# Prologue reordering in the fused linear-attention and FFN kernel: weight splitting, scale computation, FFN weight preparation and the first LN tiles

A Trainium2 kernel in raw Bass, reviewed for correctness before it was run.

## The reference

~~~python
import numpy as np
import jax
import jax.numpy as jnp
def _softmax(x, axis=-1):
    return jax.nn.softmax(x, axis=axis)
def _gelu(x):
    return jax.nn.gelu(x, approximate=True)
def _silu(x):
    return jax.nn.silu(x)
def _sigmoid(x):
    return jax.nn.sigmoid(x)
def _layernorm(x, axis=-1, eps=1e-05):
    m = jnp.mean(x, axis=axis, keepdims=True)
    v = jnp.var(x, axis=axis, keepdims=True)
    return (x - m) / jnp.sqrt(v + eps)
def _scatter_add(tgt, idx, src, axis=0):
    return tgt.at[idx].add(src)
def _segment_sum(src, seg, n):
    return jax.ops.segment_sum(src, seg, n)
kernel_name = 'mk_seq_preln_d1_jaxref_r2_7df2fe'
def setup_inputs(seed: int=0):
    np.random.seed(seed)
    _w = jnp.asarray
    def _L0_attn_setup():
        import jax, jax.numpy as jnp
        import numpy as np
        from jax import lax
        N_EMBD = 512
        N_HEAD = 16
        HEAD_DIM = N_EMBD // N_HEAD
        EPS = 1e-06
        B, T = (4, 1024)
        def _feature_map(x):
            return jax.nn.elu(x) + 1.0
        key = jax.random.key(seed)
        ks = jax.random.split(key, 5)
        scale = 1.0 / np.sqrt(N_EMBD)
        return {'x': jax.random.normal(ks[0], (B, T, N_EMBD), jnp.float32), 'W_attn': jax.random.normal(ks[1], (N_EMBD, 3 * N_EMBD), jnp.float32) * scale, 'b_attn': jax.random.normal(ks[2], (3 * N_EMBD,), jnp.float32) * 0.01, 'W_proj': jax.random.normal(ks[3], (N_EMBD, N_EMBD), jnp.float32) * scale, 'b_proj': jax.random.normal(ks[4], (N_EMBD,), jnp.float32) * 0.01}
    _L0_attn_in = _L0_attn_setup()
    def _L0_ffn_setup():
        import jax, jax.numpy as jnp
        import numpy as np
        FP8_MAX = 448.0
        SCALE = 1.0
        _FP8_DTYPE = getattr(jnp, 'float8_e4m3fn', jnp.float16)
        def quantize_e4m3(t, scale):
            return jnp.clip(t / scale, -FP8_MAX, FP8_MAX).astype(_FP8_DTYPE)
        key = jax.random.key(seed)
        kx, kw = jax.random.split(key)
        B, N, C, F = (8, 2048, 512, 512)
        x = jax.random.normal(kx, (B, N, C), dtype=jnp.float32)
        weight = jax.random.normal(kw, (F, C), dtype=jnp.float32) * 0.02
        bias = jnp.zeros((F,), dtype=jnp.float32)
        return {'x': x, 'weight': weight, 'bias': bias}
    _L0_ffn_in = _L0_ffn_setup()
    _d = {'L0_attn_x': _L0_attn_in['x'], 'L0_attn_W_attn': _L0_attn_in['W_attn'], 'L0_attn_b_attn': _L0_attn_in['b_attn'], 'L0_attn_W_proj': _L0_attn_in['W_proj'], 'L0_attn_b_proj': _L0_attn_in['b_proj'], 'L0_ffn_weight': _L0_ffn_in['weight'], 'L0_ffn_bias': _L0_ffn_in['bias']}
    _x0 = _d['L0_attn_x']
    _d['L0_attn_x'] = jax.random.normal(jax.random.fold_in(jax.random.key(seed), 1), (8, 1024, 512), dtype=_x0.dtype)
    del _x0
    return _d
def reference(L0_attn_x, L0_attn_W_attn, L0_attn_b_attn, L0_attn_W_proj, L0_attn_b_proj, L0_ffn_weight, L0_ffn_bias):
    def _L0_attn_ref(x, W_attn, b_attn, W_proj, b_proj):
        import jax, jax.numpy as jnp
        import numpy as np
        from jax import lax
        N_EMBD = 512
        N_HEAD = 16
        HEAD_DIM = N_EMBD // N_HEAD
        EPS = 1e-06
        B, T = (4, 1024)
        def _feature_map(x):
            return jax.nn.elu(x) + 1.0
        Bb, Tt, C = x.shape
        qkv = x @ W_attn + b_attn
        q, k, v = jnp.split(qkv, 3, axis=-1)
        def to_heads(t):
            return t.reshape(Bb, Tt, N_HEAD, HEAD_DIM).transpose(1, 0, 2, 3)
        q = _feature_map(to_heads(q))
        k = _feature_map(to_heads(k))
        v = to_heads(v)
        def step(carry, inp):
            kv, ksum = carry
            qt, kt, vt = inp
            kv = kv + kt[..., :, None] * vt[..., None, :]
            ksum = ksum + kt
            num = jnp.einsum('bhi,bhij->bhj', qt, kv)
            den = jnp.einsum('bhi,bhi->bh', qt, ksum)[..., None] + EPS
            return ((kv, ksum), num / den)
        init = (jnp.zeros((Bb, N_HEAD, HEAD_DIM, HEAD_DIM), x.dtype), jnp.zeros((Bb, N_HEAD, HEAD_DIM), x.dtype))
        _, y = lax.scan(step, init, (q, k, v))
        y = y.transpose(1, 0, 2, 3).reshape(Bb, Tt, C)
        return y @ W_proj + b_proj
    def _L0_ffn_ref(x, weight, bias):
        import jax, jax.numpy as jnp
        import numpy as np
        FP8_MAX = 448.0
        SCALE = 1.0
        _FP8_DTYPE = getattr(jnp, 'float8_e4m3fn', jnp.float16)
        def quantize_e4m3(t, scale):
            return jnp.clip(t / scale, -FP8_MAX, FP8_MAX).astype(_FP8_DTYPE)
        B, N, C = x.shape
        x2d = x.reshape(B * N, C)
        x_mat = quantize_e4m3(x2d, SCALE).astype(jnp.float16)
        w_mat = quantize_e4m3(weight, SCALE).astype(jnp.float16)
        out2d = (x_mat @ w_mat.T).astype(jnp.float32) * (SCALE * SCALE)
        out2d = out2d + bias
        return out2d.reshape(B, N, -1)
    x = L0_attn_x
    x = x + _L0_attn_ref(_layernorm(x, axis=-1), L0_attn_W_attn, L0_attn_b_attn, L0_attn_W_proj, L0_attn_b_proj)
    x = x + _L0_ffn_ref(_layernorm(x, axis=-1), L0_ffn_weight, L0_ffn_bias)
    return x
_drawn_inputs = setup_inputs
def setup_inputs(seed=0):
    import zlib
    import numpy as np
    out = dict(_drawn_inputs(seed))
    spreads = {'L0_ffn_bias': (0.0, 0.1)}
    factors = {'L0_attn_b_attn': 4.521, 'L0_attn_b_proj': 4.684}
    for name, (base, spread) in spreads.items():
        noise = np.random.default_rng([zlib.crc32(name.encode()), seed]).standard_normal(out[name].shape)
        drawn = base * np.exp(spread * noise) if base else spread * noise
        out[name] = jnp.asarray(drawn.astype(out[name].dtype))
    for name, factor in factors.items():
        out[name] = (out[name] * factor).astype(out[name].dtype)
    return out
~~~

## The kernel before

This version passed the check below.

~~~python
from contextlib import ExitStack
import concourse.bass as bass
from concourse import mybir
ALU = mybir.AluOpType
ACT = mybir.ActivationFunctionType
AX = mybir.AxisListType
F32 = mybir.dt.float32
F32R = mybir.dt.float32r
F16 = mybir.dt.float16
BF16 = mybir.dt.bfloat16
F8 = mybir.dt.float8e4
I32 = mybir.dt.int32
D = 512
B = 8
T = 1024
P = 128
NT = B * T // P
NB = NT // 4
PER = T // P
LN_EPS = 1e-5
DEN_EPS = 1e-6
NX = 14
NR = 3
MASK_DVE = 1
class Queues:
    ENGINES = ("pe", "act", "dve", "pool", "sp")
    def __init__(self):
        self.ops = {e: [] for e in self.ENGINES}
        self.count = {e: 0 for e in self.ENGINES}
    def do(self, eng, fn, *waits, tick=True):
        self.ops[eng].append((waits, fn, tick and (eng, 1)))
        if tick:
            self.count[eng] += 1
            return eng, self.count[eng]
        return None
    def dma(self, eng, fn, name, value, *waits):
        self.ops[eng].append((waits, fn, (name, 16)))
        return name, value
    def run(self, eng, e, sems):
        seen = {}
        for waits, fn, tick in self.ops[eng]:
            for name, value in waits:
                if seen.get(name, 0) < value:
                    e.wait_ge(sems[name], value)
                    seen[name] = value
            ins = fn(e)
            if tick:
                ins.then_inc(sems[tick[0]], tick[1])
def build(nc, x_d, wa_d, ba_d, wp_d, bp_d, wf_d, bf_d, out_d):
    ctx = ExitStack()
    with ctx:
        def sb(name, shape, dt):
            return ctx.enter_context(nc.sbuf_tensor(name, shape, dt))
        def psum(name):
            return ctx.enter_context(nc.psum_tensor(name, [P, 512], F32))
        xs = sb("xs", [P, NX, D], F32)
        xn = sb("xn", [P, 2, D], F32)
        xnhl = sb("xnhl", [P, 4, 2, D], F16)
        xt = sb("xt", [P, 8, D], F16)
        qkv = [sb(f"qkv{i}", [P, 12, D], F32) for i in range(2)]
        ktok = sb("ktok", [P, 2, D], F32)
        rel = sb("rel", [P, 2, D], F32)
        sm = sb("sm", [P, 4, D], F32)
        state = sb("state", [P, 2, D], F32)
        cum = sb("cum", [P, 2, D], F32)
        carry = sb("carry", [P, 4], F32)
        qch = sb("qch", [P, D], F32R)
        qcl = sb("qcl", [P, D], F32R)
        rden = [sb(f"rden{i}", [P, 4, D], F32) for i in range(2)]
        y = sb("y", [P, D], F32)
        yh = sb("yh", [P, 2, D], F16)
        yl = sb("yl", [P, 2, D], F16)
        x2 = sb("x2", [P, 2, D], F32)
        x28 = sb("x28", [P, D], F8)
        x2b = sb("x2b", [P, 2, D], BF16)
        x2t = sb("x2t", [P, 2, 4, P], BF16)
        o16 = sb("o16", [P, 2, D], F16)
        wh = sb("wh", [P, 4, 3 * D], F16)
        wl = sb("wl", [P, 4, 3 * D], F16)
        wph = sb("wph", [P, 4, D], F16)
        wpl = sb("wpl", [P, 4, D], F16)
        wft = sb("wft", [P, 4, D], BF16)
        causal = sb("causal", [P, P], BF16)
        blk = sb("blk", [P, P], F32)
        blkr = sb("blkr", [P, P], F32R)
        ident = sb("ident", [P, P], F32)
        bqk = sb("bqk", [P, 8], F32)
        bv = sb("bv", [P, D], F32)
        bp = sb("bp", [P, D], F32)
        bf = sb("bf", [P, D], F32)
        half = sb("half", [P, 1], F32)
        st1 = sb("st1", [P, 4, 12], F32)
        st2 = sb("st2", [P, 4, 12], F32)
        wm = sb("wm", [P, 26], F32)
        R = [psum(f"R{i}") for i in range(NR)]
        S = [psum(f"S{i}") for i in range(4)]
        Y = psum("Y")
        xth, xtl = xt[:, 0:4, :], xt[:, 4:8, :]
        UP_W, UP_P = wm[:, 5:6], wm[:, 12:13]
        UN_W, UN_V, UN_P = wm[:, 4:5], wm[:, 19:20], wm[:, 24:25]
        q = Queues()
        do = q.do
        dma_sems = ["wa0", "wa1", "wa2", "wa3", "wp", "wf", "bias", "xt0", "xt1", "xt2", "xt3", "x2t0", "x2t1"] + [f"xi{i}" for i in range(NX)] + [f"xo{i}" for i in range(NX)]
        sems = {n: ctx.enter_context(nc.semaphore(f"s_{n}")) for n in [*Queues.ENGINES, *dma_sems]}
        tok = {}
        ring = {"n": 0, "free": [()] * NR}
        def take():
            r = ring["n"] % NR
            ring["n"] += 1
            return r, ring["free"][r]
        def give(r, *tokens):
            ring["free"][r] = tokens
        def group(r, frees, mms, *waits):
            last = None
            for i, (o, a, b, start, stop) in enumerate(mms):
                last = do("pe", lambda e, o=o, a=a, b=b, s=start, t=stop: e.matmul(
                    o, a, b, start=s, stop=t, skip_group_check=True),
                    *(waits if i == 0 else ()), *(frees if i == 0 else ()), tick=i == len(mms) - 1)
            return last
        def transposes(bank, frees, ins, *waits):
            last = None
            for i, a in enumerate(ins):
                last = do("pe", lambda e, a=a, i=i: e.transpose(bank[:, i * P:(i + 1) * P], a, ident[:, :]),
                          *(waits if i == 0 else ()), *(frees if i == 0 else ()), tick=i == len(ins) - 1)
            return last
        def four(t):
            return t.rearrange("p (g m) -> p g m", g=4)
        def over(t):
            return t.unsqueeze(1).broadcast_to([P, 4, P])
        def load_x(m):
            i = m % NX
            waits = (tok["store", m - NX],) if m >= NX else (tok["wpl"],) if m >= NX - 4 else ()
            tok["load", m] = q.dma("sp", lambda e: e.dma_start(xs[:, i, :], x_d[m * P:(m + 1) * P, :]),
                                   f"xi{i}", 16 * (m // NX + 1), *waits)
        raw = qkv[1][:, :, :].rearrange("p a n -> p (a n)").rearrange("p (k n) -> p k n", k=4)
        raw_p = xs[:, NX - 4:NX, :]
        x32 = sm
        for m in range(4):
            load_x(m)
        for k in range(4):
            tok["wa", k] = q.dma("sp", lambda e, k=k: e.dma_start(raw[:, k, :], wa_d[k * P:(k + 1) * P, :]),
                                 f"wa{k}", 16)
        q.dma("act", lambda e: e.dma_start(bqk[:, :], ba_d[0:2 * D].rearrange("(i p) -> p i", p=P),
                                           allow_slow_non_contiguous=True), "bias", 16)
        q.dma("act", lambda e: e.dma_start(bp[:, :], bp_d.partition_broadcast(P)), "bias", 32)
        q.dma("act", lambda e: e.dma_start(bv[:, :], ba_d[2 * D:3 * D].partition_broadcast(P)), "bias", 48)
        tok["bias"] = q.dma("act", lambda e: e.dma_start(bf[:, :], bf_d.partition_broadcast(P)), "bias", 64)
        tok["wf"] = q.dma("sp", lambda e: e.dma_start(rden[1][:, :, :], wf_d.rearrange("(k p) n -> p k n", p=P)),
                          "wf", 16)
        for m in range(4, 10):
            load_x(m)
        tok["wp"] = q.dma("sp", lambda e: e.dma_start(raw_p, wp_d.rearrange("(k p) n -> p k n", p=P)),
                          "wp", 16)
        z = do("pool", lambda e: e.memset(ident[:, :], 0.0))
        tok["ident"] = do("pool", lambda e: e.affine_select(
            out=ident[:, :], in_=ident[:, :], compare_op=ALU.not_equal, fill=1.0, base=0,
            pattern=[[-1, P]], channel_multiplier=1), z)
        z = do("pool", lambda e: e.memset(causal[:, :], 1.0))
        tok["causal"] = do("pool", lambda e: e.affine_select(
            out=causal[:, :], in_=causal[:, :], compare_op=ALU.is_ge, fill=0.0, base=0,
            pattern=[[1, P]], channel_multiplier=-1), z)
        z = do("pool", lambda e: e.memset(blk[:, :], 0.0))
        for h in range(4):
            z = do("pool", lambda e, h=h: e.memset(blk[32 * h:32 * h + 32, 32 * h:32 * h + 32], 1.0), z)
        tok["blk"] = z
        tok["zeros"] = do("pool", lambda e: e.memset(state[:, :, :], 0.0), z)
        tok["blkr"] = do("act", lambda e: e.activation(blkr[:, :], blk[:, :], ACT.Copy), z)
        tok["half"] = do("pool", lambda e: e.memset(half[:, :], -0.5), z)
        def norm(src, dst, st, key, n, ready, reuse):
            row = st[:, n % 4, :]
            free = (tok[key, n - 4],) if n >= 4 else ()
            a = do("dve", lambda e: e.bn_stats(row[:, 0:6], src), ready, *free)
            a = do("dve", lambda e: e.bn_aggr(row[:, 6:8], row[:, 0:6]), a)
            do("dve", lambda e: e.tensor_scalar(row[:, 8:9], row[:, 6:7], -1.0, None, ALU.mult), a, tick=False)
            a = do("dve", lambda e: e.tensor_scalar(row[:, 9:10], row[:, 7:8], LN_EPS, None, ALU.add))
            a = do("pool", lambda e: e.tensor_tensor(row[:, 10:11], row[:, 9:10], half[:, :], ALU.pow), a, tok["half"])
            tok[key, n] = do("pool", lambda e: e.tensor_scalar(
                dst, src, row[:, 8:9], row[:, 10:11], ALU.add, ALU.mult), a, *reuse)
        def ln1(m):
            i = m % NX
            reuse = () if m < 2 else (tok["t1", m - 2],) if m < 6 else (tok["xnl", m - 2],)
            norm(xs[:, i, :], xn[:, m % 2, :], st1, "xn", m, tok["load", m], reuse)
        def ln1_parts(m):
            hi, lo = xnhl[:, m % 4, 0, :], xnhl[:, m % 4, 1, :]
            reuse = (tok["xt", m - 4],) if m >= 8 else ()
            a = do("act", lambda e: e.activation(hi, xn[:, m % 2, :], ACT.Copy), tok["xn", m], *reuse)
            tok["xnl", m] = do("dve", lambda e: e.tensor_tensor(lo, xn[:, m % 2, :], hi, ALU.subtract), a, *reuse)
        def add_bp(m):
            i = m % NX
            tok["xb", m] = do("pool", lambda e: e.tensor_tensor(xs[:, i, :], xs[:, i, :], bp[:, :], ALU.add),
                              tok["xn", m], tok["bias"])
        def t1(m):
            j, t = divmod(m, 4)
            cols = slice(t * P, (t + 1) * P)
            if j:
                tok["xt", m] = q.dma("sp", lambda e: e.dma_start(
                    xt[:, :, cols], xnhl[:, t, :, :].rearrange("p a n -> p (a n)"), transpose=True),
                    f"xt{t}", 16 * j, tok["xnl", m], tok["qkv", j - 1, 8 + t])
                return
            r, free = take()
            tok["t1", m] = transposes(R[r], free, [xn[:, m % 2, k * P:(k + 1) * P] for k in range(4)],
                                      tok["xn", m], tok["ident"])
            tok["x32", m] = do("act", lambda e: e.activation(x32[:, :, cols], four(R[r][:, :]), ACT.Copy),
                               tok["t1", m])
            give(r, tok["x32", m])
        def t1_parts(m):
            cols = slice(m * P, (m + 1) * P)
            a = do("act", lambda e: e.activation(xth[:, :, cols], x32[:, :, cols], ACT.Copy), tok["x32", m])
            tok["xt", m] = do("pool", lambda e: e.tensor_tensor(xtl[:, :, cols], x32[:, :, cols], xth[:, :, cols],
                                                                ALU.subtract), a)
        def direct_q():
            banks = [(*take(), i) for i in range(3)]
            banks = [(R[r], r, free, i) for r, free, i in banks] + [(Y, None, (), 3)]
            for k in range(4):
                for bank, r, free, i in banks:
                    cols = slice(i * P, (i + 1) * P)
                    tok["qkv", 0, i] = group(r, free if k == 0 else (), [(bank[:, :], raw[:, k, cols], x32[:, k, :],
                                                                         k == 0, k == 3)],
                                             tok["wa", k], *(tok["x32", t] for t in range(4)))
            return banks
        def phi(j, i, bank, un):
            dst = qkv[j % 2]
            reuse = (tok["av", 4 * j - 5], tok["qc", j - 2, i % 4]) if j >= 2 else ()
            do("act", lambda e: e.activation(dst[:, i, :], bank[:, :], ACT.Exp, scale=un, bias=bqk[:, i:i + 1]),
               tok["qkv", j, i], tok["bias"], *reuse)
            u = tok.get("nrel", 0)
            tok["nrel"] = u + 1
            a = do("act", lambda e: e.activation(rel[:, u % 2, :], bank[:, :], ACT.Relu, scale=un,
                                                 bias=bqk[:, i:i + 1]),
                   *((tok["phi_n", u - 2],) if u >= 2 else ()))
            tok["phi", j, i] = tok["phi_n", u] = do("dve", lambda e: e.scalar_tensor_tensor(
                dst[:, i, :], dst[:, i, :], 1.0, rel[:, u % 2, :], ALU.min, ALU.add), a)
            return a
        def proj_qkv(j, i):
            dst = qkv[j % 2]
            r, free = take()
            mms = []
            last_use = (tok["av", 4 * j - 5],) if j >= 2 else ()
            if i < 8:
                cols = slice(i * P, (i + 1) * P)
                for k in range(4):
                    for a, b in ((wh, xth), (wh, xtl), (wl, xth)):
                        mms.append((R[r][:, :], a[:, k, cols], b[:, k, :], not mms, len(mms) == 11))
                tok["qkv", j, i] = group(r, free, mms, *(tok["xt", 4 * j + t] for t in range(4)), tok["w", i // 2],
                                         tok["up_w"])
                give(r, phi(j, i, R[r], UN_W))
            else:
                t = i - 8
                cols = slice(t * P, (t + 1) * P)
                for k in range(4):
                    for a, b in ((xth, wh), (xth, wl), (xtl, wh)):
                        mms.append((R[r][:, :], a[:, k, cols], b[:, k, 2 * D:], not mms, len(mms) == 11))
                tok["qkv", j, i] = group(r, free, mms, tok["xt", 4 * j + t], tok["w", 5])
                tok["v", j, t] = do("dve", lambda e: e.scalar_tensor_tensor(
                    dst[:, i, :], R[r][:, :], UN_V, bv[:, :], ALU.mult, ALU.add),
                    tok["qkv", j, i], tok["up_w"], tok["bv"], *last_use)
                give(r, tok["v", j, t])
        def denominators(j, g):
            src = qkv[j % 2]
            u = 4 * j + g
            c = cum[:, g % 2, :]
            start = 0.0 if j % 2 == 0 else carry[:, g:g + 1]
            reuse = (tok["qcl", u - 2],) if u >= 2 else ()
            a = do("dve", lambda e: e.tensor_tensor_scan(c, src[:, 4 + g, :], src[:, 4 + g, :], start,
                                                         ALU.add, ALU.bypass),
                   tok["phi", j, 4 + g], *reuse, *((tok["carry", j - 1, g],) if j % 2 else ()))
            if j % 2 == 0:
                a = tok["carry", j, g] = do("dve", lambda e: e.tensor_copy(carry[:, g:g + 1], c[:, D - 1:D]), a)
            tok["qc", j, g] = do("pool", lambda e: e.tensor_tensor(c, c, src[:, g, :], ALU.mult), a,
                                 tok["phi", j, g])
        def den_parts(j, g):
            u = 4 * j + g
            c = cum[:, g % 2, :]
            reuse = (tok["den", u - 1],) if u else ()
            a = do("act", lambda e: e.activation(qch[:, :], c, ACT.Copy), tok["qc", j, g], *reuse)
            tok["qcl", u] = do("dve", lambda e: e.tensor_tensor(qcl[:, :], c, qch[:, :].bitcast(F32), ALU.subtract),
                               a, *reuse)
        def den(j, g):
            u = 4 * j + g
            r, free = take()
            mms = [(R[r][:, :], blkr[:, :], qch[:, :], True, False), (R[r][:, :], blkr[:, :], qcl[:, :], False, True)]
            tok["den", u] = group(r, free, mms, tok["blkr"], tok["qcl", u])
            reuse = (tok["y", 4 * j - 5],) if j >= 2 else (tok["wft"],)
            tok["dene", j, g] = do("act", lambda e: e.activation(rden[j % 2][:, g, :], R[r][:, :], ACT.Copy,
                                                                 bias=DEN_EPS), tok["den", u], *reuse)
            give(r, tok["dene", j, g])
        def invert(j, g, c):
            cols = slice(c * P, (c + 1) * P)
            tok["rden", j, g, c] = do("dve", lambda e: e.reciprocal(rden[j % 2][:, g, cols], rden[j % 2][:, g, cols]),
                                      tok["dene", j, g])
        def parts(n):
            j, c = divmod(n, 4)
            return qkv[j % 2], j, c, slice(c * P, (c + 1) * P)
        def k_tokens(n):
            src, j, c, cols = parts(n)
            if n % PER == PER - 1:
                return
            free = (tok["y", n - 2],) if n >= 2 else (tok["q_direct"],)
            a = transposes(Y, free, [src[:, 4 + g, cols] for g in range(4)],
                           *(tok["phi", j, 4 + g] for g in range(4)))
            tok["ktok", n] = do("act", lambda e: e.activation(ktok[:, n % 2, :], Y[:, :], ACT.Copy), a,
                                *((tok["delta", n - 2],) if ("delta", n - 2) in tok else ()))
        def scores(n, groups):
            src, j, c, cols = parts(n)
            mm = {}
            for g in groups:
                for h in range(4):
                    rows = slice(32 * h, 32 * h + 32)
                    free = (tok["s_read", n - 1, h],) if n and g == 0 else ()
                    mm[h] = do("pe", lambda e, g=g, h=h, rows=rows: e.matmul(
                        S[h][:, g * P:(g + 1) * P], src[rows, 4 + g, cols], src[rows, g, cols],
                        start=True, stop=True),
                        tok["phi", j, g], tok["phi", j, 4 + g], *free, tick=g == 3)
            if 3 not in groups:
                return
            for h in range(4):
                reuse = (tok["av", n - 1],) if n else (tok["xt", 3], tok["qkv", 0, 3])
                if h < MASK_DVE:
                    tok["s_read", n, h] = tok["sm", n, h] = do("dve", lambda e, h=h: e.tensor_tensor(
                        four(sm[:, h, :]), four(S[h][:, :]), over(causal[:, :]), ALU.mult),
                        mm[h], tok["causal"], *reuse)
                else:
                    a = do("act", lambda e, h=h: e.activation(sm[:, h, :], S[h][:, :], ACT.Copy), mm[h], *reuse)
                    tok["s_read", n, h] = a
                    tok["sm", n, h] = do("pool", lambda e, h=h: e.affine_select(
                        out=four(sm[:, h, :]), in_=four(sm[:, h, :]), compare_op=ALU.is_ge, fill=0.0, base=0,
                        pattern=[[0, 4], [1, P]], channel_multiplier=-1), a)
        def update(n):
            src, j, c, cols = parts(n)
            if n % PER == PER - 1:
                return
            r, free = take()
            mms = [(R[r][32 * h:32 * h + 32, 32 * g:32 * g + 32], ktok[:, n % 2, at:at + 32], src[:, 8 + c, at:at + 32],
                    True, True) for g in range(4) for h in range(4) for at in [(4 * g + h) * 32]]
            tok["delta", n] = group(r, free, mms, tok["ktok", n], tok["v", j, c])
            waits = [tok["delta", n], tok["zeros"]]
            if n:
                waits.append(tok["av", n - 1])
            if n % PER:
                waits.append(tok["state", n])
            for h in range(4):
                rows = slice(32 * h, 32 * h + 32)
                fresh = R[r][rows, 0:P].rearrange("p (g m) -> p g m", g=4)
                new = four(state[rows, (n + 1) % 2, :])[:, :, rows]
                old = four(state[rows, n % 2, :])[:, :, rows]
                if n % PER == 0:
                    a = do("dve", lambda e, new=new, fresh=fresh: e.tensor_copy(new, fresh), *waits, tick=h == 3)
                else:
                    a = do("dve", lambda e, new=new, old=old, fresh=fresh: e.tensor_tensor(new, fresh, old, ALU.add),
                           *waits, tick=h == 3)
            tok["state", n + 1] = a
            give(r, a)
        def values(n):
            src, j, c, cols = parts(n)
            first = n % PER == 0
            free = [tok["y", n - 1]] if n else []
            if ("ktok", n + 1) in tok:
                free.append(tok["ktok", n + 1])
            if not first:
                for g in range(4):
                    do("pe", lambda e, g=g: e.matmul(
                        Y[:, g * P:(g + 1) * P], state[:, n % 2, g * P:(g + 1) * P], src[:, g, cols],
                        start=g == 0, stop=False, skip_group_check=True), tok["state", n], *free, tick=False)
            for g in range(4):
                for h in range(4):
                    col = (4 * g + h) * 32
                    a = do("pe", lambda e, g=g, h=h, col=col: e.matmul(
                        Y[32 * h:32 * h + 32, g * P:(g + 1) * P], src[:, 8 + c, col:col + 32],
                        sm[:, h, g * P:(g + 1) * P], start=first and g == 0, stop=True, skip_group_check=True),
                        tok["sm", n, h], tok["v", j, c], *free, tick=g == 3 and h == 3)
            tok["av", n] = a
            reuse = (tok["yl", n - 1], tok["yh", n - 1]) if n else ()
            tok["y", n] = do("dve", lambda e: e.tensor_tensor(four(y[:, :]), four(Y[:, :]),
                                                                  rden[j % 2][:, :, cols], ALU.mult),
                             a, *(tok["rden", j, g, c] for g in range(4)), *reuse)
            reuse = (tok["proj", n - 2],) if n >= 2 else ()
            tok["yh", n] = do("act", lambda e: e.activation(yh[:, n % 2, :], y[:, :], ACT.Copy), tok["y", n], *reuse)
            tok["yl", n] = do("pool", lambda e: e.tensor_tensor(
                yl[:, n % 2, :], y[:, :], yh[:, n % 2, :], ALU.subtract), tok["yh", n], *reuse)
        def proj(n):
            r, free = take()
            mms = []
            for g in range(4):
                for a, b in ((yh, wph), (yh, wpl), (yl, wph)):
                    mms.append((R[r][:, :], a[:, n % 2, g * P:(g + 1) * P], b[:, g, :], not mms, len(mms) == 11))
            tok["proj", n] = group(r, free, mms, tok["yl", n], tok["wpl"])
            x = xs[:, n % NX, :]
            a = do("dve", lambda e: e.scalar_tensor_tensor(x, R[r][:, :], UN_P, x, ALU.mult, ALU.add),
                   tok["proj", n], tok["xb", n])
            give(r, a)
            norm(x, x2[:, n % 2, :], st2, "x2", n, a, (tok["x28", n - 2] if n >= 2 else tok["wf_tmp"],))
            tok["x1b", n] = do("pool", lambda e: e.tensor_tensor(x, x, bf[:, :], ALU.add), tok["x2", n])
        def t2(n):
            i = n % 2
            if n >= NT - 2:
                r, free = take()
                a = transposes(R[r], free, [x2[:, i, k * P:(k + 1) * P] for k in range(4)], tok["x2", n])
                a = tok["x28", n] = do("act", lambda e: e.activation(x28[:, :], R[r][:, :], ACT.Copy, saturate=False),
                                       a, tok["x2b", n - 1])
                give(r, a)
                tok["x2t", n] = tok["x2b", n] = do("act", lambda e: e.activation(
                    x2t[:, i, :, :], four(x28[:, :]), ACT.Copy), a, tok["ffn", n - 2])
                return
            a = tok["x28", n] = do("act", lambda e: e.activation(x28[:, :], x2[:, i, :], ACT.Copy, saturate=False),
                                   tok["x2", n], *((tok["x2b", n - 1],) if n else ()))
            tok["x2b", n] = do("act", lambda e: e.activation(x2b[:, i, :], x28[:, :], ACT.Copy), a,
                               *((tok["x2t", n - 2],) if n >= 2 else ()))
            tok["x2t", n] = q.dma("sp", lambda e: e.dma_start(x2t[:, i, :, :], x2b[:, i, :], transpose=True),
                                  f"x2t{i}", 16 * (n // 2 + 1), tok["x2b", n],
                                  *((tok["ffn", n - 2],) if n >= 2 else ()))
        def ffn(n):
            r, free = take()
            mms = [(R[r][:, :], x2t[:, n % 2, k, :], wft[:, k, :], k == 0, k == 3) for k in range(4)]
            tok["ffn", n] = group(r, free, mms, tok["x2t", n], tok["wft"])
            a = do("act", lambda e: e.activation(o16[:, n % 2, :], R[r][:, :], ACT.Copy), tok["ffn", n],
                   *((tok["out", n - 2],) if n >= 2 else ()))
            give(r, a)
            x = xs[:, n % NX, :]
            tok["out", n] = do("dve", lambda e: e.tensor_tensor(x, o16[:, n % 2, :], x, ALU.add), a, tok["x1b", n])
            tok["store", n] = q.dma("sp", lambda e: e.dma_start(out_d[n * P:(n + 1) * P, :], x),
                                    f"xo{n % NX}", 16 * (n // NX + 1), tok["out", n])
        def pow2(dst, src, *waits):
            return do("dve", lambda e: e.tensor_scalar(dst.bitcast(I32), src.bitcast(I32), 0x7F800000, None,
                                                       ALU.bitwise_and), *waits)
        def peak(src, dst, *waits):
            return do("dve", lambda e: e.tensor_reduce(dst, src, AX.X, ALU.max, apply_absolute_value=True), *waits)
        def scale(at, top, free):
            a = do("pool", lambda e: e.partition_all_reduce(wm[:, at + 1:at + 2], wm[:, at:at + 1], P,
                                                            bass.bass_isa.ReduceOp.absmax), top, free)
            tok["pool_ready"] = do("pool", lambda e: e.memset(wm[:, at + 6:at + 7], 0.0), a)
            a = do("dve", lambda e: e.tensor_scalar(wm[:, at + 2:at + 3], wm[:, at + 1:at + 2], 2.0 ** -80, 2.0 ** 80,
                                                    ALU.max, ALU.min), a)
            a = pow2(wm[:, at + 3:at + 4], wm[:, at + 2:at + 3], a)
            a = do("dve", lambda e: e.tensor_scalar(wm[:, at + 4:at + 5], wm[:, at + 3:at + 4], 2.0 ** -13, None,
                                                    ALU.mult), a)
            return do("dve", lambda e: e.reciprocal(wm[:, at + 5:at + 6], wm[:, at + 4:at + 5]), a)
        ln1(0)
        for m in range(4):
            if m < 3:
                ln1(m + 1)
            t1(m)
        banks = direct_q()
        for k in range(4):
            a = peak(raw[:, k, :], wm[:, 20 + k:21 + k], tok["wa", k])
            if k > 0:
                t1_parts(k - 1)
        a = peak(wm[:, 20:24], wm[:, 0:1], a)
        tok["up_w"] = scale(0, a, tok["blk"])
        t1_parts(3)
        def attn_weight(i):
            cols = slice(i * 256, (i + 1) * 256)
            a = do("act", lambda e: e.activation(wh[:, :, cols], raw[:, :, cols], ACT.Copy, scale=UP_W),
                   tok["up_w"])
            tok["w", i] = do("dve", lambda e: e.scalar_tensor_tensor(
                wl[:, :, cols], raw[:, :, cols], UP_W, wh[:, :, cols], ALU.mult, ALU.subtract), a)
        def v_scale():
            a = peak(bv[:, :], wm[:, 14:15], tok["bias"], tok["up_w"])
            a = do("dve", lambda e: e.scalar_tensor_tensor(wm[:, 15:16], wm[:, 3:4], 2.0 * D, wm[:, 14:15],
                                                           ALU.mult, ALU.add), a)
            a = pow2(wm[:, 16:17], wm[:, 15:16], a)
            a = do("dve", lambda e: e.tensor_scalar(wm[:, 17:18], wm[:, 16:17], 2.0 ** -14, None, ALU.mult), a)
            a = do("dve", lambda e: e.reciprocal(wm[:, 18:19], wm[:, 17:18]), a)
            do("dve", lambda e: e.tensor_tensor(wm[:, 19:20], wm[:, 4:5], wm[:, 18:19], ALU.mult), a, tick=False)
            do("dve", lambda e: e.tensor_tensor(wm[:, 24:25], wm[:, 11:12], wm[:, 17:18], ALU.mult), a, tick=False)
            tok["bv"] = do("dve", lambda e: e.tensor_scalar(bv[:, :], bv[:, :], wm[:, 18:19], None, ALU.mult))
        def proj_scale():
            a = peak(raw_p.rearrange("p k n -> p (k n)"), wm[:, 7:8], tok["wp"])
            tok["up_p"] = scale(7, a, tok["pool_ready"])
        def proj_weight():
            a = do("act", lambda e: e.activation(wph[:, :, :], raw_p, ACT.Copy, scale=UP_P), tok["up_p"])
            tok["wpl"] = do("dve", lambda e: e.scalar_tensor_tensor(wpl[:, :, :], raw_p, UP_P, wph[:, :, :],
                                                                    ALU.mult, ALU.subtract), a)
        def ffn_weight():
            w = rden[1][:, :, :]
            lo = x2[:, 0, :].bitcast(F8).rearrange("p (k n) -> p k n", k=4)
            hi = x2[:, 1, :].bitcast(F8).rearrange("p (k n) -> p k n", k=4)
            tmp = rden[0][:, :, :]
            a = do("dve", lambda e: e.tensor_scalar(lo, w, 240.0, -240.0, ALU.min, ALU.max, saturate=False),
                   tok["wf"])
            yield
            a = do("dve", lambda e: e.tensor_scalar(tmp, w, 0.5, 224.0, ALU.mult, ALU.min))
            a = do("dve", lambda e: e.tensor_scalar(hi, tmp, -224.0, None, ALU.max, saturate=False), a)
            yield
            b = do("pool", lambda e: e.tensor_tensor(w, w, w, ALU.mult), a)
            a = do("dve", lambda e: e.scalar_tensor_tensor(tmp, hi, 2.0, lo, ALU.mult, ALU.subtract), a)
            yield
            b = do("dve", lambda e: e.tensor_scalar(w, w, 128.0 * 128.0, None, ALU.is_gt), b)
            a = do("pool", lambda e: e.tensor_tensor(tmp, tmp, w, ALU.mult), a, b)
            yield
            a = do("pool", lambda e: e.tensor_tensor(w, tmp, lo, ALU.add), a)
            tok["wf_tmp"] = a
            yield
            for k in range(4):
                r, free = take()
                b = transposes(R[r], free, [w[:, f, k * P:(k + 1) * P] for f in range(4)], a, tok["ident"])
                tok["wft"] = do("act", lambda e, r=r, k=k: e.activation(wft[:, k, :], R[r][:, :], ACT.Copy), b)
                give(r, tok["wft"])
            yield
        weight = ffn_weight()
        def direct_phi(i):
            bank, r, _, _ = banks[i]
            a = tok["q_direct"] = phi(0, i, bank, 1.0)
            if r is not None:
                give(r, a)
        attn_weight(2)
        direct_phi(0)
        next(weight)
        attn_weight(3)
        direct_phi(1)
        direct_phi(2)
        proj_qkv(0, 4)
        direct_phi(3)
        attn_weight(4)
        next(weight)
        proj_qkv(0, 5)
        attn_weight(5)
        next(weight)
        ln1(4)
        ln1(5)
        proj_qkv(0, 6)
        proj_scale()
        v_scale()
        next(weight)
        proj_qkv(0, 7)
        ln1_parts(4)
        ln1_parts(5)
        ln1(6)
        ln1(7)
        next(weight)
        attn_weight(0)
        attn_weight(1)
        for t in range(4):
            proj_qkv(0, 8 + t)
            if t == 0:
                ln1_parts(6)
                ln1_parts(7)
            t1(4 + t)
        next(weight)
        k_tokens(0)
        denominators(0, 0)
        denominators(0, 1)
        order = (0, 4, 1, 5, 2, 6, 3, 7, 8, 9, 10, 11)
        follow = {i: [] for i in range(14)}
        for g in range(4):
            i = 2 * g + 2
            follow[i + 3].append((den, g))
            for c in range(4):
                follow[i + 4 + c // 2].append((invert, g, c))
            follow[i].append((denominators, g))
            follow[i + 1].append((den_parts, g))
        def ahead_of(j, i):
            if j < NB:
                proj_qkv(j, order[i])
                run(follow[i], j)
        def run(steps, j):
            for fn, *args in steps:
                fn(j, *args)
        first = ([(den_parts, 0)],
                 [(den, 0), (denominators, 2), (den_parts, 1)],
                 [(den, 1), (denominators, 3), (den_parts, 2)],
                 [(den, 2), (den_parts, 3)],
                 [(den, 3)] + [(invert, g, 0) for g in range(4)])
        for n in range(NT + 2):
            j, c = divmod(n, 4)
            if n < NT:
                last = c == 3 and j + 2 < NB
                if n + 8 < NT:
                    ln1(n + 8)
                    add_bp(n + 8)
                now = first if n == 0 else ((),) * 5
                scores(n, (0, 1))
                run(now[0], 0)
                if c == 0 and j:
                    run(follow[12], j)
                if last:
                    t1(4 * j + 8)
                ahead_of(j + 1, 3 * c)
                if c == 0 and j:
                    run(follow[13], j)
                run(now[1], 0)
                scores(n, (2, 3))
                run(now[2], 0)
                if n + 8 < NT:
                    ln1_parts(n + 8)
                if n == 0:
                    proj_weight()
                    for m in range(8):
                        add_bp(m)
                if last:
                    t1(4 * j + 9)
                ahead_of(j + 1, 3 * c + 1)
                run(now[3], 0)
                if last:
                    t1(4 * j + 10)
            if n == NT:
                proj(NT - 1)
            if 2 <= n:
                t2(n - 2)
            if n < NT:
                update(n)
                if n + 1 < NT:
                    k_tokens(n + 1)
                if j == 0 and c:
                    for g in range(4):
                        invert(0, g, c)
                ahead_of(j + 1, 3 * c + 2)
                if last:
                    t1(4 * j + 11)
                if n + 10 < NT:
                    load_x(n + 10)
                run(now[4], 0)
                values(n)
            if 2 <= n:
                ffn(n - 2)
            if 1 <= n < NT:
                proj(n - 1)
        q.ops["sp"].append(([tok["store", n] for n in range(NT - NX, NT)], None, None))
        block = ctx.enter_context(nc.Block())
        @block.sync
        def _(e):
            last = q.ops["sp"].pop()
            q.run("sp", e, sems)
            for name, value in last[0]:
                e.wait_ge(sems[name], value)
        @block.scalar
        def _(e):
            q.run("act", e, sems)
        @block.vector
        def _(e):
            q.run("dve", e, sems)
        @block.gpsimd
        def _(e):
            q.run("pool", e, sems)
        @block.tensor
        def _(e):
            q.run("pe", e, sems)
_INS = ["L0_attn_x", "L0_attn_W_attn", "L0_attn_b_attn", "L0_attn_W_proj", "L0_attn_b_proj", "L0_ffn_weight",
        "L0_ffn_bias"]
def kernel(**inputs):
    import numpy as np
    import concourse.bacc as bacc
    from concourse.bass_utils import run_bass_kernel_spmd
    nc = bacc.Bacc("TRN2", target_bir_lowering=False, num_devices=1)
    arrays, args = {}, []
    for name in _INS:
        a = np.ascontiguousarray(inputs[name])
        if name == "L0_attn_x":
            a = a.reshape(B * T, D)
        arrays[f"in_{name}"] = a
        args.append(nc.dram_tensor(f"in_{name}", a.shape, mybir.dt.from_np(a.dtype), kind="ExternalInput").ap())
    args.append(nc.dram_tensor("out_0", (B * T, D), F32, kind="ExternalOutput").ap())
    build(nc, *args)
    r = run_bass_kernel_spmd(nc, [arrays], core_ids=[0])
    return r.results[0]["out_0"].reshape(B, T, D)
~~~

## The change

The change re-times the prologue so that each engine meets its work closer to when it is needed. The FFN weight preparation starts earlier and gains one more step, so that the Pool square overlaps other DVE work. LN of tiles 4 to 7 is interleaved with the first K projections. The last Q-weight slice and the projection-weight scale move out of the way, to just before the main loop, and the `UN_P` product moves into `proj_scale` because `v_scale` now runs first.

~~~diff
--- before.py
+++ after.py
@@ -460,13 +460,13 @@
             a = pow2(wm[:, 16:17], wm[:, 15:16], a)
             a = do("dve", lambda e: e.tensor_scalar(wm[:, 17:18], wm[:, 16:17], 2.0 ** -14, None, ALU.mult), a)
             a = do("dve", lambda e: e.reciprocal(wm[:, 18:19], wm[:, 17:18]), a)
             do("dve", lambda e: e.tensor_tensor(wm[:, 19:20], wm[:, 4:5], wm[:, 18:19], ALU.mult), a, tick=False)
-            do("dve", lambda e: e.tensor_tensor(wm[:, 24:25], wm[:, 11:12], wm[:, 17:18], ALU.mult), a, tick=False)
             tok["bv"] = do("dve", lambda e: e.tensor_scalar(bv[:, :], bv[:, :], wm[:, 18:19], None, ALU.mult))
         def proj_scale():
             a = peak(raw_p.rearrange("p k n -> p (k n)"), wm[:, 7:8], tok["wp"])
-            tok["up_p"] = scale(7, a, tok["pool_ready"])
+            a = tok["up_p"] = scale(7, a, tok["pool_ready"])
+            do("dve", lambda e: e.tensor_tensor(wm[:, 24:25], wm[:, 11:12], wm[:, 17:18], ALU.mult), a, tick=False)
         def proj_weight():
             a = do("act", lambda e: e.activation(wph[:, :, :], raw_p, ACT.Copy, scale=UP_P), tok["up_p"])
             tok["wpl"] = do("dve", lambda e: e.scalar_tensor_tensor(wpl[:, :, :], raw_p, UP_P, wph[:, :, :],
                                                                     ALU.mult, ALU.subtract), a)
@@ -481,8 +481,9 @@
             a = do("dve", lambda e: e.tensor_scalar(tmp, w, 0.5, 224.0, ALU.mult, ALU.min))
             a = do("dve", lambda e: e.tensor_scalar(hi, tmp, -224.0, None, ALU.max, saturate=False), a)
             yield
             b = do("pool", lambda e: e.tensor_tensor(w, w, w, ALU.mult), a)
+            yield
             a = do("dve", lambda e: e.scalar_tensor_tensor(tmp, hi, 2.0, lo, ALU.mult, ALU.subtract), a)
             yield
             b = do("dve", lambda e: e.tensor_scalar(w, w, 128.0 * 128.0, None, ALU.is_gt), b)
             a = do("pool", lambda e: e.tensor_tensor(tmp, tmp, w, ALU.mult), a, b)
@@ -502,34 +503,33 @@
             a = tok["q_direct"] = phi(0, i, bank, 1.0)
             if r is not None:
                 give(r, a)
         attn_weight(2)
+        next(weight)
+        next(weight)
+        next(weight)
         direct_phi(0)
-        next(weight)
         attn_weight(3)
         direct_phi(1)
         direct_phi(2)
+        next(weight)
         proj_qkv(0, 4)
         direct_phi(3)
+        ln1(4)
         attn_weight(4)
+        proj_qkv(0, 5)
+        ln1(5)
         next(weight)
-        proj_qkv(0, 5)
         attn_weight(5)
-        next(weight)
-        ln1(4)
-        ln1(5)
         proj_qkv(0, 6)
-        proj_scale()
         v_scale()
-        next(weight)
-        proj_qkv(0, 7)
         ln1_parts(4)
         ln1_parts(5)
         ln1(6)
+        proj_qkv(0, 7)
         ln1(7)
         next(weight)
         attn_weight(0)
-        attn_weight(1)
         for t in range(4):
             proj_qkv(0, 8 + t)
             if t == 0:
                 ln1_parts(6)
@@ -538,8 +538,10 @@
         next(weight)
         k_tokens(0)
         denominators(0, 0)
         denominators(0, 1)
+        attn_weight(1)
+        proj_scale()
         order = (0, 4, 1, 5, 2, 6, 3, 7, 8, 9, 10, 11)
         follow = {i: [] for i in range(14)}
         for g in range(4):
             i = 2 * g + 2
~~~

## The check

The check is the build for the chip, then a run in the instruction-level simulator with its race detector on. The run must end, and the outputs must be finite and agree with the reference within bounds. The ways it can end:

A. it passes
B. a data race: two accesses to the same memory (SBUF, PSUM or DRAM) that nothing orders, a PSUM bank conflict among them
C. a semaphore race: a wait that different increments can meet, or an increment or clear that is not ordered with a wait and can change what the wait sees
D. deadlock or hang: instructions wait on each other for ever, whether the build finds the cycle, the simulator stops, or the run times out
E. NaN or inf turns up in an output or on the way
F. wrong values: finite, but they differ from the reference by more than the check allows
G. a read of memory that was never written or still holds another tile's data, or an access out of bounds
H. the build refuses the kernel: no space, an operand or instruction that the hardware rules do not allow, or a check of the builder such as low-precision accumulation
I. the chip stops the program with an error

## The review, before the run

**Deadlock.** Every wait names a token already produced in program order, and each engine's queue follows that order, so no cycle can form. Key lookups also hold. `tok["pool_ready"]` comes from `scale(0)`, `tok["bv"]` exists before `proj_qkv(0, 8)`, and `tok["xnl", 4]` and `tok["xnl", 5]` exist before `ln1(6)` and `ln1(7)`. `tok["up_p"]` exists before `proj_weight()`.

**Generator.** There are now seven segments and seven `next(weight)` calls (3+1+1+1+1). After the new yield, `a` is still the `hi` token and `b` the square's token, so both consumers wait correctly. `rden[0]`, `rden[1]` and `x2` are still protected by `tok["wft"]` and `tok["wf_tmp"]`.

**PSUM ring.** `t1` takes R0, R1, R2, R0 and `direct_q` takes R1, R2, R0. All three `direct_phi` gives precede `proj_qkv(0, 4)`, which takes R1. The four FFN transposes take R0, R1, R2, R0, so `proj_qkv(1, 0)` takes R1 with an ACT token. `Y` is guarded by `q_direct`. Safe.

**`wm` columns.** `wm[:, 24:25]` now waits on the `scale(7)` reciprocal. `wm[:, 17:18]` was finished in `v_scale`. Its reader in `proj(0)` comes after a chain through `tok["y", 0]`, a later DVE tick. Safe.

**`xn`, `st1`, `xnhl`.** `ln1(4)` and `ln1(5)` wait on `t1(2)` and `t1(3)`. `ln1(6)` and `ln1(7)` wait on `xnl` 4 and 5. Safe.

**`raw`, which is `qkv[1]`.** This place deserves the least trust. `raw[:, k, n]` sits at element `1536*k + n` of `qkv[1]`, so block 0 of `qkv[1]` is `raw[:, 0, 0:512]`. `attn_weight(1)` reads columns 256:512 of every `k`, so it reads elements 256..511 of that block. It reads them on ACT for `wh` and on DVE for `wl`.

The first overwrite is `phi(1, 0)`: `e.activation(dst[:, i, :], bank[:, :], ACT.Exp, ...)` with `dst = qkv[1]`. For `j < 2` its `reuse` is `()`. It waits only on `tok["qkv", 1, 0]` and `tok["bias"]`.

The DVE read in `wl[:, :, cols], raw[:, :, cols], UP_W, wh[:, :, cols]` needs a path from `tok["w", 1]` to that Exp.

- The matmul group for `(1, 0)` waits on `tok["w", i // 2]`, which is `tok["w", 0]`. It also waits on `up_w`, `xt` 4..7 and R1's free token (the ACT copy of `wft` for k=1).
- The `xt` DMAs wait on `xnl` 4..7 and `qkv(0, 8..11)`, all issued before the new place of `attn_weight(1)`.
- Between the two, ACT runs only `den_parts(0, 0)`. It waits on `qc(0, 0)`, whose DVE input is `carry(0, 0)`, also before `attn_weight(1)`.
- PE in that stretch runs `scores(0, (0, 1))`, waiting on old `phi` tokens.
- `proj_scale`, `ln1(8)` and `add_bp(8)` do come after `tok["w", 1]`, but neither ACT nor PE waits on them before the Exp.

So no path exists. The old order had one by position: `attn_weight(1)` preceded `ln1_parts(6)` on DVE. `xnl(6)` therefore covered it, and `xt(6)` carried that into `qkv(1, 0)`. Moving the call after `denominators(0, 1)` cuts that path. The first group that waits on `tok["w", 1]` is `(1, 2)`, which is too late.

The overlap can also be real in time. ACT needs `qc(0, 0)`, one 512-column copy and a PE group that may already be done. DVE must finish the second scan and then read 1024 fp32 elements per lane. As the Trainium skill's architecture overview says, engines run independently and only semaphores order them. If the Exp wins, `wl` is computed from corrupted weights. The race detector should object first.

**Other `raw` readers.** `direct_q` reads on PE precede `qkv(1, 0)`. Slices 2 to 5 and 0 precede `xnl(6)` on DVE. Only slice 1 is exposed.

**Numerics, shapes and build.** The operands are unchanged and only their order moved.

Chances: A 8%, B 86%, C 1%, D 1%, E 1%, F 2%, G 0.5%, H 0.3%, I 0.2%.

Forecast: B.

## The result

The version failed with a data race.

~~~text
RaceCondition: Single-core race (core 0)
WRITE(qkv1) without proper synchronization with prior op READ(qkv1) which is DVE instruction #79, but this WRITE is only synchronized with DVE instructions through #76.
Prior Instruction I-2728 : DVE TensorScalarPtr wait:S[s_act]>=40 out=[dt.float16@wl_set+256:[[6144, 128], [1536, 4], [1, 256]]] in=[dt.float32@qkv1_set+256:[[6144, 128], [1536, 4], [1, 256]], dt.float32@wm_set+5:[[26, 128], [1, 1]], dt.float16@wh_set+256:[[6144, 128], [1536, 4], [1, 256]]] op0=AluOpType.mult reverse0=False op1=AluOpType.subtract reverse1=False apply_transpose=False is_tensor_scalar_addr=False is_scalar_tensor_tensor=True is_tensor_tensor_scan=False negate_second_output=False  update:S[s_dve]++1
Current Instruction I-692 : ACT Activation wait:S[s_pe]>=34 out=[dt.float32@qkv1_set:[[6144, 128], [1, 512]]] in=[dt.float32@R1_set:[[512, 128], [1, 512]], dt.float32@bqk_set:[[8, 128], [1, 1]], dt.float32@wm_set+4:[[26, 128], [1, 1]], 0] func=ActivationFunctionType.Exp  update:S[s_act]++1
~~~

## The repair

A later version passed the same check. Against the failing version:

~~~diff
--- before.py
+++ after.py
@@ -220,7 +220,7 @@
             return banks
         def phi(j, i, bank, un):
             dst = qkv[j % 2]
-            reuse = (tok["av", 4 * j - 5], tok["qc", j - 2, i % 4]) if j >= 2 else ()
+            reuse = (tok["av", 4 * j - 5], tok["qc", j - 2, i % 4]) if j >= 2 else (tok["w", 1],) if j else ()
             do("act", lambda e: e.activation(dst[:, i, :], bank[:, :], ACT.Exp, scale=un, bias=bqk[:, i:i + 1]),
                tok["qkv", j, i], tok["bias"], *reuse)
             u = tok.get("nrel", 0)
@@ -534,12 +534,13 @@
             if t == 0:
                 ln1_parts(6)
                 ln1_parts(7)
+            if t == 1:
+                attn_weight(1)
             t1(4 + t)
         next(weight)
         k_tokens(0)
         denominators(0, 0)
         denominators(0, 1)
-        attn_weight(1)
         proj_scale()
         order = (0, 4, 1, 5, 2, 6, 3, 7, 8, 9, 10, 11)
         follow = {i: [] for i in range(14)}
~~~

## Which parts matter

Each of these was run through the same check:

- only the part of the repair at lines 223 to 223 (from `reuse = (tok["av", 4 * j - 5], tok["qc", j - 2, i % 4]) if j >= 2 else`) of the failing version: passed the check
- only the part of the repair at lines 537 to 537 (from `t1(4 + t)`) of the failing version: failed with a data race, as before

## Why

**The fault.** `raw` is a view of `qkv[1]`, so `raw[:, k, n]` is element `1536*k + n` of a `qkv1` row. `attn_weight(1)` takes `cols` 256:512. Its DVE instruction for `wl` reads `raw[:, :, cols]`, which for k = 0 is elements 256 to 511. These lie in block 0 of `qkv[1]`.

Block 0 is overwritten by the first instruction of `phi(1, 0)`, the `ACT.Exp` into `dst[:, i, :]`. For `j < 2` its `reuse` was `()`. It therefore waited only on `tok["qkv", j, i]` and `tok["bias"]`. No line tied it to `tok["w", 1]`.

Until this change the order of calls supplied the tie. `attn_weight(1)` stood ahead of `ln1_parts(6)` and of `denominators(0, 0)`, and later waits on those DVE results covered the read. The change put the call after `denominators(0, 1)`.

**How the message comes about.** These counts run in program order.

- DVE: the `wl` read is instruction 79, including the un-ticked ones (semaphore tick 70). Just before it come the scan and carry copy of `denominators(0, 0)`, numbers 75 and 76, and those of `denominators(0, 1)`, numbers 77 and 78.
- ACT: the `wh` copy of `attn_weight(1)` is tick 40, which is the `wait:S[s_act]>=40` on the prior instruction.
- PE: the group for `("qkv", 1, 0)` is tick 34, which is the `wait:S[s_pe]>=34` on the Exp. It uses ring bank R1, also as printed.

Before the Exp, ACT runs `den_parts(0, 0)`. That waits on the Pool product `tok["qc", 0, 0]`, which waits on `tok["carry", 0, 0]`, DVE instruction 76. The PE group's waits reach no later DVE instruction: `tok["w", 0]`, `up_w`, the `xt` DMAs and the bank's free token all come earlier. Hence the Exp is synchronised "through #76" and the read is #79.

Only block 0 was open. The other three runs of the slice lie in blocks 3, 6 and 9. The group for `("qkv", 1, 2)` waits on `tok["w", 1]` and comes before the writes of blocks 6 and 3. Block 9 is written by DVE itself, behind waits on later PE work.

**The repair.** The part at line 223 gives the `j == 1` `ACT.Exp` instructions a wait on `tok["w", 1]`. Alone it passed. It is a true cure: a semaphore wait on the completion of the read, placed before the write. It cannot close a cycle: the read, the ACT `wh` copy it waits on and the DVE work ahead of it were all queued earlier in program order, and every wait names a token already produced.

The insertion before line 537, run alone, failed with a data race. By its line number that part is only the added call under `if t == 1:`. The deletion of the old `attn_weight(1)` sits further down, at line 542. With the insertion alone the call would be made twice, and the second would still read `raw` after the carry copy of `denominators(0, 0)`. This reading fits "as before", but that run's message is not shown.

The full move (insertion and deletion) without line 223 was not run. By the code it would put the `wl` read ahead of `carry(0, 0)` on DVE, so the old kind of positional cover would return. In the full repair the move is not needed for the check. It lets the read finish earlier, so the new wait should cost less (not run).

The extra `yield`, the reordered `ln1` calls, `proj_scale` and the `wm[:, 24:25]` product have no part in the fault. All of them remain in the run with line 223 alone, which passed.

**Not settled.** No run shows whether the Exp actually overtakes the read in time.

## On a chip

It could do harm: if ACT's Exp ran ahead of DVE's read, part of `wl` for Q columns 256 to 511 would be computed from activations instead of weights, and later Q projections would be wrong with no error raised. This rests on the code, which has no wait between the two, and on the Trainium skill's "Trainium Architecture — The Big Picture", which says the engines run in parallel unless a semaphore orders them. Whether the timing would ever lose the race on a chip is not shown.

## The review in hindsight

The review named the fault and the letter. The deciding step was working out that `raw[:, k, n]` is element `1536*k + n` of `qkv[1]`, then asking for "a path from `tok["w", 1]` to that Exp". It followed the waits of ACT and PE ahead of the Exp, and the latest DVE result among those it lists is `carry(0, 0)`. That is exactly the tool's "#76", three instructions before the read. Its claim that only slice 1 is exposed also agrees with the run in which a wait on `tok["w", 1]` alone passed.

One small gap: "The old order had one by position" names only the path through `xnl(6)` and `xt(6)`. The old order also had a second path, through `carry(0, 0)` and `qc(0, 0)` to `den_parts(0, 0)` on ACT. Seeing it would have shown how far the call could move and still be covered: up to before `denominators(0, 0)`, not past it.

## What to carry to other kernels

When a scratch view shares memory with a working buffer, list every reader of the view and check that waits or an explicit drain put the first overwrite behind each, directly or through other engines, above all where a first-trip branch leaves the reuse list empty. If the only cover is that a call stands earlier in an engine's queue, moving that call can remove it without any wait being edited. After a reorder, find for each overwrite the last instruction of the reading engine that its waits, and those ahead of it in its own queue, reach, directly or through other engines, and compare it with the reader's new place.
